# A change to a kernel

A Trainium2 kernel in raw Bass. Each change is traced through the code before it is run; then its result is given, and at the end why.

## The inputs

The reference program's inputs, by name, type and shape:

~~~text
x: float32 [6250, 128]
src: int32 [100000]
dst: int32 [100000]
edge_attr_16: float32 [100000, 16]
edge_attr_64: float32 [100000, 64]
edge_type_16: int32 [100000]
edge_weight: float32 [100000]
node_vec: float32 [6250]
L0_gnn_W_rel: float32 [3, 16, 128, 128]
L0_gnn_b_rel: float32 [3, 128]
L0_gnn_W_loop: float32 [3, 128, 128]
L0_gnn_W_gat: float32 [3, 128, 128]
L0_gnn_attn_l: float32 [3, 4, 32]
L0_gnn_attn_r: float32 [3, 4, 32]
L0_gnn_b_gat: float32 [3, 128]
L0_gnn_W_fuse: float32 [256, 128]
L0_gnn_b_fuse: float32 [128]
L0_gnn_W_gate: float32 [129, 128]
L0_gnn_b_gate: float32 [128]
L1_gnn_W1: float32 [128, 128]
L1_gnn_b1: float32 [128]
L1_gnn_g1: float32 [128]
L1_gnn_bt1: float32 [128]
L1_gnn_We1: float32 [256, 128]
L1_gnn_be1: float32 [128]
L1_gnn_We2: float32 [128, 1]
L1_gnn_be2: float32 [1]
L1_gnn_Wn1: float32 [128, 128]
L1_gnn_bn1: float32 [128]
L1_gnn_Wn2: float32 [128, 1]
L1_gnn_bn2: float32 [1]
L1_gnn_Wg: float32 [256, 128]
L1_gnn_bg: float32 [128]
L1_gnn_g2: float32 [128]
L1_gnn_bt2: float32 [128]
L2_gnn_W_lin: float32 [128, 128]
L2_gnn_W_edge: float32 [128, 16]
L2_gnn_att_src: float32 [1, 4, 32]
L2_gnn_att_dst: float32 [1, 4, 32]
L2_gnn_att_edge: float32 [1, 4, 32]
L2_gnn_bias: float32 [128]
L2_gnn_ln_gamma: float32 [128]
L2_gnn_ln_beta: float32 [128]
L3_gnn_Wt: float32 [1, 64]
L3_gnn_bt: float32 [64]
L3_gnn_Wq1: float32 [128, 128]
L3_gnn_bq1: float32 [128]
L3_gnn_Wk1: float32 [128, 128]
L3_gnn_bk1: float32 [128]
L3_gnn_Wv1: float32 [128, 128]
L3_gnn_bv1: float32 [128]
L3_gnn_We1: float32 [128, 128]
L3_gnn_Wskip1: float32 [128, 128]
L3_gnn_bskip1: float32 [128]
L3_gnn_Wq2: float32 [128, 128]
L3_gnn_bq2: float32 [128]
L3_gnn_Wk2: float32 [128, 128]
L3_gnn_bk2: float32 [128]
L3_gnn_Wv2: float32 [128, 128]
L3_gnn_bv2: float32 [128]
L3_gnn_We2: float32 [128, 128]
L3_gnn_Wskip2: float32 [128, 128]
L3_gnn_bskip2: float32 [128]
~~~

## The kernel

This version passes the check below. Parts that the changes do not touch are left out, as marked.

~~~python
from contextlib import ExitStack
import concourse.bass as bass
from concourse import mybir
F32 = mybir.dt.float32
BF16 = mybir.dt.bfloat16
I32 = mybir.dt.int32
U32 = mybir.dt.uint32
ALU = mybir.AluOpType
ACT = mybir.ActivationFunctionType
AX = mybir.AxisListType.X
P = 128
NODES, EDGES, D = 6250, 100000, 128
RELS, HEADS, DH = 16, 4, 32
NBINS = -(-NODES // P)
LAST = NODES - (NBINS - 1) * P
NB = 7
NSTEPS = NBINS // NB
# ... lines 18 to 21 left out
GPS = 4
ST = GPS * GT
NGROUPS = (EDGES + NBINS * (GE - 1)) // GE
NSUPER = -(-NGROUPS // GPS)
NGROUPS = NSUPER * GPS
NTILES = NGROUPS * GT
SLOTS = NTILES * P
RING = 4
REC = 64 + 16 + 4
SOURCE, PLACE, TYPE, WEIGHT = 80, 81, 82, 83
# ... lines 32 to 37 stand in the diff
class Chain:
    def __init__(self, engine, sem, start=0):
        self.engine, self.sem, self.start, self.n = engine, sem, start, 0
    def link(self, ins):
        ins.then_inc(self.sem, 1)
        self.n += 1
        self.engine.wait_ge(self.sem, self.start + self.n)
# ... lines 45 to 51 left out
    def until(self, mark):
        self.engine.wait_ge(self.sem, self.start + mark)
    def catch_up(self):
        if self.n:
            self.engine.wait_ge(self.sem, self.start + self.n)
    def end(self, per):
        assert self.n == per, self.n
def hold(engine, sem, value):
    if not isinstance(value, int) or value > 0:
        engine.wait_ge(sem, value)
def park(engine):
    engine.nop(nofuse=True)
def steps(engine, count, step):
    step(0)
    with engine.Fori(1, count) as t:
        step(t)
def bins_of(t):
    return bass.ds(t * NB, NB)
# ... lines 70 to 73 left out
def over_bins(vec):
    return vec[:, :].unsqueeze(1).to_broadcast([P, NB, D])
def load_row(sp, tile, vec, loaded):
    sp.dma_start(tile[:, :], vec.partition_broadcast(P)).then_inc(loaded, 16)
class Pass:
# ... lines 79 to 92 left out
    def buffer(self, name, shape=(P, NB, D), dt=F32):
        return self.stack.enter_context(self.g.nc.sbuf_tensor(f"{self.name}_{name}", list(shape), dt))
    def gathers_before(self, slots=RING):
        before = list(self.g.seen)
# ... lines 97 to 99 left out
    def semaphore(self, name):
        self.used.append(self.stack.enter_context(self.g.nc.semaphore(f"{self.name}_{name}")))
        return self.used[-1]
def flip(pe, g, src, tile_ready, ready, flipped):
    pe.wait_ge(tile_ready, ready)
    for j in range(NB):
        ins = pe.transpose(g.bank[0][:, j * D:(j + 1) * D], src[:, j, :], g.ident[:, :])
    ins.then_inc(flipped, 1)
def keep_flipped(act, g, dst, flipped, value, kept):
    act.wait_ge(flipped, value)
    act.activation(flat(dst), g.bank[0][:, 0:NB * D], ACT.Copy).then_inc(kept, 1)
def product(pe, g, bank, pairs, made):
    for j in range(NB):
        for n, (tT, w) in enumerate(pairs):
            ins = pe.matmul(g.bank[bank][:, j * D:(j + 1) * D], tT[:, j, :], w,
                            start=n == 0, stop=n == len(pairs) - 1)
    ins.then_inc(made, 1)
def bank_tiles(g, n):
    return g.bank[n][:, 0:NB * D].rearrange("p (b c) -> p b c", c=D)
def normalise(v, c, tile, square, stat, variance_ready, deviation_ready, value):
    def wide(col):
        return stat[:, col, :].unsqueeze(2).to_broadcast([P, NB, D])
# ... lines 122 to 134 left out
def attended(v, c, g, t, tile, denom):
    z = g.acc[:, bins_of(t), D:D + ZW].rearrange("p b (h z) -> p b h z", h=HEADS)
    c.link(v.tensor_scalar(denom[:, :, :], z[:, :, :, DH], 1e-16, None, ALU.add))
    c.link(v.reciprocal(denom[:, :, :], denom[:, :, :]))
    c.link(v.tensor_tensor(heads_of(tile[:, :, :]), z[:, :, :, 0:DH],
                           denom[:, :, :].unsqueeze(3).to_broadcast([P, NB, HEADS, DH]), ALU.mult))
ATTENDED_LINKS = 3
def node_scores(v, c, zrow, prod, weights, out):
    z = zrow[:, :, :].rearrange("p b (h z) -> p b h z", h=HEADS)[:, :, :, 0:DH]
    w = weights[:, :].rearrange("p (h c) -> p h c", h=HEADS).unsqueeze(1).to_broadcast([P, NB, HEADS, DH])
# ... lines 145 to 150 left out
def attention_sources(g, name, inp, w_z, flip_w, w_src, w_dst, layer=None):
    a, nc = g.a, g.nc
    rel = layer is not None
    with Pass(g, name) as p:
        wz_in, wz = p.buffer("wz_in", (P, D)), p.buffer("wz", (P, D))
        asrc, adst = p.buffer("asrc", (P, D)), p.buffer("adst", (P, D))
        cur, curT, prod = p.buffer("cur"), p.buffer("curT"), p.buffer("prod")
# ... lines 158 to 176 stand in the diff
                sp.dma_start(wz_in[:, :], w_z).then_inc(loaded, 16)
                load_row(sp, asrc, w_src, loaded)
                load_row(sp, adst, w_dst, loaded)
                if rel:
                    sp.dma_start(w_rel[:, :, :], a["L0_gnn_W_rel"][layer].rearrange("r d o -> d r o")
                                 ).then_inc(loaded, 16)
# ... lines 183 to 217 stand in the diff
                weight = wz_in
                if flip_w:
                    pe.transpose(g.bank[1][:, 0:D], wz_in[:, :], g.ident[:, :]).then_inc(wflip, 1)
                    pe.wait_ge(wkept, 1)
                    weight = wz
                def step(t):
                    if rel:
# ... lines 225 to 228 left out
                    pe.wait_ge(kept, t + 1)
                    hold(pe, z_kept, t)
                    product(pe, g, 1, [(curT, weight[:, :])], z_made)
                    if not rel:
                        return
# ... lines 234 to 240 stand in the diff
                                                w_rel[:, r:r + 4, :].rearrange("p r c -> p (r c)"),
                                                start=True, stop=True)
                            ins.then_inc(rel_made, 1)
                steps(pe, NSTEPS, step)
            @block.scalar
            def _(act):
                if flip_w:
                    act.wait_ge(wflip, 1)
                    act.activation(wz[:, :], g.bank[1][:, 0:D], ACT.Copy).then_inc(wkept, 1)
                def step(t):
                    hold(act, rel_made if rel else z_made, t * (2 * NB if rel else 1))
# ... lines 252 to 266 stand in the diff
            def _(v):
                c = Chain(v, chain)
                clear_sums(v, c, g)
                v.wait_ge(loaded, n_loads)
                PER = 6
                def step(t):
# ... lines 273 to 277 left out
                    ins = node_scores(v, d, zrow, prod, asrc, zv[:, :, :, DH])
                    ins.then_inc(rows_ready, 1)
                    v.wait_ge(rows_ready, t + 1)
                    d.link(node_scores(v, d, zrow, prod, adst, er[:, :, :]))
# ... lines 282 to 286 left out
                    v.tensor_tensor(part[2], er[:, :, :], part[1], ALU.subtract).then_inc(dst_kept, 1)
                    d.end(PER)
                    if rel:
                        v.wait_ge(loop_made, t + 1)
                        v.tensor_tensor(g.acc[:, bins_of(t), 0:D], bank_tiles(g, 0), over_bins(b_rel), ALU.add
# ... lines 292 to 299 stand in the diff
    gated, last = layer == 0, layer == 2
    with Pass(g, f"close0{layer}") as p:
        w_fuse, b_gat, b_fuse = p.buffer("w_fuse", (P, 2, D)), p.buffer("b_gat", (P, D)), p.buffer("b_fuse", (P, D))
        w_gate, b_gate, w_tw = p.buffer("w_gate", (P, D)), p.buffer("b_gate", (P, D)), p.buffer("w_tw", (P, D))
        rel, gat, hc = p.buffer("rel"), p.buffer("gat"), p.buffer("hc")
        relT, gatT, denom = p.buffer("relT"), p.buffer("gatT"), p.buffer("denom", (P, NB, HEADS))
        stat, square = p.buffer("stat", (P, 4, NB)), p.buffer("square")
        loaded, tile_ready, flipped, kept = (p.semaphore("weights_in"), p.semaphore("tile_ready"), p.semaphore("flipped"),
# ... lines 308 to 314 stand in the diff
        with nc.Block() as block:
            @block.sync
            def _(sp):
                sp.dma_start(w_fuse[:, :, :], a["L0_gnn_W_fuse"].rearrange("(k p) c -> p k c", k=2)
                             ).then_inc(loaded, 16)
                load_row(sp, b_gat, a["L0_gnn_b_gat"][layer], loaded)
                load_row(sp, b_fuse, a["L0_gnn_b_fuse"], loaded)
# ... lines 322 to 327 stand in the diff
                pe.wait_ge(loaded, 96)
                def step(t):
                    hold(pe, kept, F * t)
                    flip(pe, g, rel, tile_ready, 2 * t + 1, flipped)
                    pe.wait_ge(kept, F * t + 1)
                    flip(pe, g, gat, tile_ready, 2 * t + 2, flipped)
                    pe.wait_ge(kept, F * t + 2)
                    hold(pe, hc_kept, t)
                    product(pe, g, 1, [(relT, w_fuse[:, 0, :]), (gatT, w_fuse[:, 1, :])], made)
                    if gated:
                        flip(pe, g, hc, hc_kept, t + 1, flipped)
# ... lines 339 to 341 left out
                steps(pe, NSTEPS, step)
            @block.scalar
            def _(act):
                def step(t):
# ... lines 346 to 348 left out
                    if gated:
# ... lines 350 to 352 left out
                        act.activation(flat(gat), flat(rel), ACT.Sigmoid).then_inc(gate_made, 1)
                    if last:
                        deviation(act, stat, variance_ready, t + 1, deviation_ready)
                steps(act, NSTEPS, step)
            @block.vector
            def _(v):
# ... lines 359 to 362 left out
                PER = ATTENDED_LINKS + (2 + NORM_LINKS if last else 1) + (1 if gated else 0)
                def step(t):
                    d = Chain(v, chain, t * PER + 1)
                    hold(v, flipped, F * t)
                    v.tensor_scalar(rel[:, :, :], g.acc[:, bins_of(t), 0:D], 1.0, None, ALU.mult
# ... lines 368 to 371 left out
                    v.tensor_tensor(hc[:, :, :], bank_tiles(g, 1), over_bins(b_fuse), ALU.add
                                    ).then_inc(hc_kept, 1)
                    v.wait_ge(hc_kept, t + 1)
                    if gated:
                        v.wait_ge(made, M * t + 2)
                        v.tensor_tensor(rel[:, :, :], bank_tiles(g, 2), over_bins(b_gate), ALU.add
                                        ).then_inc(gate_in, 1)
# ... lines 379 to 384 stand in the diff
                        d.link(v.tensor_scalar(g.x[:, bins_of(t), :], hc[:, :, :], 1.0, None, ALU.mult))
                    else:
                        d.link(v.tensor_scalar(g.h[:, bins_of(t), :], hc[:, :, :], 0.0, None, ALU.max))
                    d.end(PER)
                steps(v, NSTEPS, step)
def gated_sources(g):
    a, nc = g.a, g.nc
    with Pass(g, "source1") as p:
# ... lines 393 to 395 left out
        cur, curT, square, stat = p.buffer("cur"), p.buffer("curT"), p.buffer("square"), p.buffer("stat", (P, 4, NB))
        hc, row = p.buffer("hc"), p.buffer("row", (P, NB, 2 * D + 1))
        loaded, nv_zero, tile_ready, flipped, kept = (p.semaphore("weights_in"), p.semaphore("node_vec_cleared"),
                                                      p.semaphore("tile_ready"), p.semaphore("flipped"), p.semaphore("kept"))
        made, bank_read, rows_ready, rows_out, chain = (p.semaphore("product_made"), p.semaphore("product_read"),
                                                        p.semaphore("rows_ready"), p.semaphore("rows_out"),
                                                        p.semaphore("chain"))
        a_kept, h_ready = p.semaphore("a_kept"), p.semaphore("h_ready")
        variance_ready, deviation_ready = p.semaphore("variance_ready"), p.semaphore("deviation_ready")
        with nc.Block() as block:
            @block.sync
            def _(sp):
# ... lines 408 to 411 left out
                full = (NBINS - 1) * P
                sp.wait_ge(nv_zero, 1)
                sp.dma_start(nv[:, 0:NBINS - 1], a["node_vec"][0:full].rearrange("(b p) -> p b", p=P),
                             allow_slow_non_contiguous=True).then_inc(loaded, 16)
                sp.dma_start(nv[0:LAST, NBINS - 1:NBINS], a["node_vec"][full:NODES].unsqueeze(1)
                             ).then_inc(loaded, 16)
                tab = g.table1.rearrange("(b p) c -> p b c", p=P)
                def step(t):
                    sp.wait_ge(rows_ready, t + 1)
                    park(sp)
                    sp.wait_ge(a_kept, t + 1)
                    park(sp)
                    sp.dma_start(tab[:, bins_of(t), :], row[:, :, :]).then_inc(rows_out, 16)
                steps(sp, NSTEPS, step)
                sp.wait_ge(rows_out, 16 * NSTEPS)
            @block.tensor
            def _(pe):
# ... lines 429 to 440 left out
                steps(pe, NSTEPS, step)
            @block.scalar
            def _(act):
                def step(t):
# ... lines 445 to 450 left out
                    hold(act, rows_out, 16 * t)
                    act.activation(row[:, :, D:2 * D], bank_tiles(g, 2), ACT.Copy).then_inc(a_kept, 1)
                steps(act, NSTEPS, step)
            @block.vector
            def _(v):
# ... lines 456 to 460 left out
                def step(t):
# ... lines 462 to 473 left out
                    hold(v, rows_out, 16 * t)
                    v.tensor_copy(row[:, :, 0:D], hc[:, :, :])
                    v.tensor_tensor(row[:, :, 2 * D], nv[:, bins_of(t)], nv[:, bins_of(t)], ALU.max
                                    ).then_inc(rows_ready, 1)
# ... lines 478 to 483 left out
                steps(v, NSTEPS, step)
def gated_close(g):
    a, nc = g.a, g.nc
    with Pass(g, "close1") as p:
# ... lines 488 to 490 left out
        gin, gate, square, stat = p.buffer("gin"), p.buffer("gate"), p.buffer("square"), p.buffer("stat", (P, 4, NB))
        loaded, tile_ready, flipped, kept = (p.semaphore("weights_in"), p.semaphore("tile_ready"), p.semaphore("flipped"),
                                             p.semaphore("kept"))
        made, gate_in, gate_made, chain = (p.semaphore("product_made"), p.semaphore("gate_in"), p.semaphore("gate_made"),
                                           p.semaphore("chain"))
        variance_ready, deviation_ready = p.semaphore("variance_ready"), p.semaphore("deviation_ready")
        with nc.Block() as block:
# ... lines 498 to 504 left out
            def _(pe):
# ... lines 506 to 514 left out
                steps(pe, NSTEPS, step)
            @block.scalar
            def _(act):
# ... lines 518 to 525 left out
                steps(act, NSTEPS, step)
            @block.vector
            def _(v):
# ... lines 529 to 549 left out
                steps(v, NSTEPS, step)
def edge_attention_close(g):
    a, nc = g.a, g.nc
    with Pass(g, "close2") as p:
        bias, gamma, beta = (p.buffer(n, (P, D)) for n in ("bias", "gamma", "beta"))
        y, low, square, stat = p.buffer("y"), p.buffer("low"), p.buffer("square"), p.buffer("stat", (P, 4, NB))
        denom = p.buffer("denom", (P, NB, HEADS))
        loaded, low_ready, low_made, chain = (p.semaphore("weights_in"), p.semaphore("low_ready"), p.semaphore("low_made"),
                                              p.semaphore("chain"))
        variance_ready, deviation_ready = p.semaphore("variance_ready"), p.semaphore("deviation_ready")
        with nc.Block() as block:
# ... lines 561 to 566 left out
            def _(act):
# ... lines 568 to 572 left out
                steps(act, NSTEPS, step)
            @block.vector
            def _(v):
# ... lines 576 to 593 left out
                steps(v, NSTEPS, step)
def conv_sources(g, k, inp):
    a, nc = g.a, g.nc
    with Pass(g, f"source3{k}") as p:
# ... lines 598 to 600 left out
        cur, curT, qs, row = p.buffer("cur"), p.buffer("curT"), p.buffer("qs"), p.buffer("row", (P, NB, D + ZW))
        loaded, tile_ready, flipped, kept = (p.semaphore("weights_in"), p.semaphore("tile_ready"), p.semaphore("flipped"),
                                             p.semaphore("kept"))
        made, taken, rows_ready, rows_out, chain = (p.semaphore("product_made"), p.semaphore("products_taken"),
                                                    p.semaphore("rows_ready"), p.semaphore("rows_out"), p.semaphore("chain"))
        with nc.Block() as block:
            @block.sync
            def _(sp):
# ... lines 609 to 611 left out
                tab = g.table3.rearrange("(b p) c -> p b c", p=P)
                def step(t):
                    sp.wait_ge(rows_ready, t + 1)
                    park(sp)
                    sp.dma_start(tab[:, bins_of(t), :], row[:, :, :]).then_inc(rows_out, 16)
                steps(sp, NSTEPS, step)
                sp.wait_ge(rows_out, 16 * NSTEPS)
            @block.tensor
            def _(pe):
                pe.wait_ge(loaded, 128)
                def step(t):
# ... lines 623 to 625 left out
                    for bank, n in ((1, "k"), (2, "v"), (3, "q"), (0, "skip")):
                        product(pe, g, bank, [(curT, w[n][:, :])], made)
                steps(pe, NSTEPS, step)
            @block.scalar
            def _(act):
# ... lines 631 to 633 left out
                steps(act, NSTEPS, step)
            @block.vector
            def _(v):
# ... lines 637 to 643 left out
                def step(t):
# ... lines 645 to 650 left out
                    v.tensor_tensor(rz, heads_of(bank_tiles(g, 2)), bv, ALU.add).then_inc(rows_ready, 1)
# ... lines 652 to 660 left out
def conv_close(g, last):
    nc = g.nc
    with Pass(g, f"close3{int(last)}") as p:
        y, square, stat = p.buffer("y"), p.buffer("square"), p.buffer("stat", (P, 4, NB))
        denom = p.buffer("denom", (P, NB, HEADS))
        chain, variance_ready, deviation_ready = (p.semaphore("chain"), p.semaphore("variance_ready"),
                                                  p.semaphore("deviation_ready"))
        written = p.semaphore("result_written")
        PER = ATTENDED_LINKS + (3 + NORM_LINKS if last else 1)
        with nc.Block() as block:
            if last:
# ... lines 672 to 675 left out
                def _(sp):
                    sp.wait_ge(chain, NSTEPS * PER)
                    full = (NBINS - 1) * P
                    sp.dma_start(g.out[0:full, :].rearrange("(b p) c -> p b c", p=P), g.x[:, 0:NBINS - 1, :]
                                 ).then_inc(written, 16)
                    sp.dma_start(g.out[full:NODES, :], g.x[0:LAST, NBINS - 1, :]).then_inc(written, 16)
# ... lines 682 to 697 left out
def superblocks(engine, step):
    def full(q, s):
# ... lines 700 to 711 left out
def superblock_pairs(engine, step):
# ... lines 713 to 715 left out
    full = (NSUPER - 1) // RING
# ... lines 717 to 761 left out
def attention_edges(g, name, table, index, scored_edges=False, conv=None):
# ... lines 763 to 767 left out
    with Pass(g, name) as p:
# ... lines 769 to 793 left out
        (ring_kept, onehot_made, onehot_flipped, flipped_kept, dst_spread, parts_made, parts_flipped, parts_kept,
         scores_spread, group_scanned, max_made, max_spread, arg_made, weight_made, rate_made, rows_weighted,
         sums_made, sums_taken, chain, cleared) = (p.semaphore(n) for n in (
# ... lines 797 to 815 left out
        with nc.Block() as block:
# ... lines 817 to 946 left out
            def _(act):
# ... lines 948 to 953 left out
                def step(n, m, o):
                    if n:
# ... lines 956 to 959 left out
                        if conv is not None:
                            onehotT = wideT[s][:, :, :].rearrange("p t c -> p (t c)")
                            act.activation(onehotT, flip_b[:, :], ACT.Copy).then_inc(flipped_kept, 1)
# ... lines 963 to 985 left out
            def _(v):
# ... lines 987 to 995 left out
                def convolve_half(n, half, c):
# ... lines 997 to 1000 left out
                    v.wait_ge(half_ready, 2 * u + half + 1)
# ... lines 1002 to 1162 left out
def gated_edges(g):
    a, nc = g.a, g.nc
    W = 2 * D + 1
    with Pass(g, "edges1") as p:
# ... lines 1167 to 1177 left out
        rel, half_pi = p.buffer("rel", (P, ST)), p.buffer("half_pi", (P, 1))
# ... lines 1179 to 1185 left out
        (ring_kept, onehot_made, onehot_flipped, flipped_kept, dst_spread, dot_made, gate_made, rows_weighted,
         sums_made, sums_taken, chain, loaded, angle_made, cos_made, feat_flipped, featT_kept) = (
             p.semaphore(n) for n in (
# ... lines 1189 to 1193 left out
        with nc.Block() as block:
# ... lines 1195 to 1199 left out
            def _(sp):
# ... lines 1201 to 1211 left out
                def store(q, s):
                    u = q * 2 + s
                    sp.wait_ge(featT_kept, u + 1)
                    park(sp)
                    sp.dma_start(g.edge_feat[:, bass.ds(u * (ST * P), ST * P)], featT[:, s, :]
# ... lines 1217 to 1229 left out
            def _(pe):
                def step(n, o):
                    if n:
# ... lines 1233 to 1239 left out
                        bins.append(load_bin(pe, g, u, 1))
                    if o:
                        sum_group(o, 0)
                    if n:
                        bins.append(load_bin(pe, g, u, 2))
                    if o:
                        sum_group(o, 1)
                    if n:
                        bins.append(load_bin(pe, g, u, 3))
                    if n:
                        pe.wait_ge(flipped_kept, u + 1)
                        hold(pe, dot_made, u)
                        for j in range(ST):
                            ins = pe.matmul(dst_b[:, j * P:(j + 1) * P], flippedT[:, j, :],
                                            g.dst[:, bass.ds(bins[j // GT], 1), :].rearrange("p b c -> p (b c)"),
# ... lines 1255 to 1278 left out
            def _(act):
                act.wait_ge(loaded, 64)
                act.wait_ge(chain, 1)
                def step(n, o):
# ... lines 1283 to 1287 left out
                    act.activation(flippedT[:, :, :].rearrange("p t c -> p (t c)"), flip_b[:, :], ACT.Copy
# ... lines 1289 to 1295 left out
                    act.activation(featT[:, s, :], feat_b[:, :], ACT.Copy).then_inc(featT_kept, 1)
# ... lines 1297 to 1301 left out
            def _(v):
# ... lines 1303 to 1310 left out
                def take(o, k, bins):
                    u = number(o)
                    v.wait_ge(sums_made, GPS * u + k + 1)
                    acc = sums[:, bass.ds(bins[k], 1), :].rearrange("p b c -> p (b c)")
                    v.tensor_tensor(acc, acc, sum_b[k % 2], ALU.add).then_inc(sums_taken, 1)
                    v.wait_ge(sums_taken, GPS * u + k + 1)
                def step(n, o):
                    if o:
# ... lines 1319 to 1321 left out
                        v.tensor_tensor(rh, rh, gate[:, :].unsqueeze(2).to_broadcast([P, ST, D]), ALU.mult
                                        ).then_inc(rows_weighted, 1)
                        bins = load_bins(v, g, u)
                    if n:
# ... lines 1326 to 1329 left out
                        c.link(v.tensor_tensor(rel[:, :], rows[s][:, :, 2 * D], g.rel_t[:, tiles_of(u)],
                                               ALU.subtract))
                        c.link(v.tensor_tensor(angle[:, :, :], rel[:, :].unsqueeze(2).to_broadcast(wide),
                                               wt[:, :].unsqueeze(1).to_broadcast(wide), ALU.mult))
                        c.link(v.tensor_tensor(angle[:, :, :], angle[:, :, :],
                                               bt[:, :].unsqueeze(1).to_broadcast(wide), ALU.add))
# ... lines 1336 to 1355 left out
                    if n:
                        c.link(v.scalar_tensor_tensor(ra, ra, 0.0, we2[:, :].unsqueeze(1).to_broadcast([P, ST, D]),
# ... lines 1358 to 1369 left out
def program(nc, a, out):
    ctx = ExitStack()
    with ctx:
        def sb(name, shape, dt=F32):
            return ctx.enter_context(nc.sbuf_tensor(name, shape, dt))
# ... lines 1375 to 1377 left out
        def sem(name):
            counter[0] += 1
            return ctx.enter_context(nc.semaphore(f"{name}_{counter[0]}"))
        bank = [ctx.enter_context(nc.psum_tensor(f"bank{i}", [P, 1024], F32)) for i in range(4)]
        rec = dram("rec", [SLOTS, REC])
        bins_d = dram("bins_d", [NGROUPS])
        table0 = dram("table0", [NBINS * P * RELS, D + ZW])
        table1 = dram("table1", [NBINS * P, 2 * D + 1])
        table2 = dram("table2", [NBINS * P, ZW])
        table3 = dram("table3", [NBINS * P, D + ZW])
        edge_feat = dram("edge_feat", [P, NTILES * P])
        score_d = dram("score_d", [P, NTILES * HEADS])
# ... lines 1390 to 1392 left out
        before = sb("before", [P, P])
# ... lines 1394 to 1400 left out
        acc = sb("acc", [P, NBINS, D + ZW])
# ... lines 1402 to 1409 left out
        edge_score = sb("edge_score", [P, NTILES, HEADS])
        bin_row = sb("bin_row", [1, NGROUPS], I32)
        tw_mean = sb("tw_mean", [P, 1])
        with ExitStack() as ph:
# ... lines 1414 to 1419 left out
            with nc.Block() as block:
# ... lines 1421 to 1426 left out
                def _(sp):
                    full = (NBINS - 1) * P
                    sp.dma_start(x[:, 0:NBINS - 1, :], a["x"][0:full, :].rearrange("(b p) c -> p b c", p=P)
                                 ).then_inc(counted, 16)
                    sp.wait_ge(padded, 1)
                    sp.dma_start(x[0:LAST, NBINS - 1, :], a["x"][full:NODES, :]).then_inc(counted, 16)
                    sp.wait_ge(counted, 32)
                @block.vector
                def _(v):
# ... lines 1436 to 1456 left out
                    digit_i, digit, other = (ph.enter_context(nc.sbuf_tensor(f"digit{n}", [P, P], dt))
                                             for n, dt in enumerate((I32, F32, F32)))
                    v.tensor_copy(digit_of[:, 0, :], place1[:, 0:16])
                    v.tensor_copy(digit_of[:, 1, :], place0[:, 0:16])
                    c.link(v.tensor_scalar(digit_i[:, :], c_i[:, :], 4, None, ALU.arith_shift_right))
                    c.link(v.tensor_scalar(digit[:, :], digit_i[:, :], float(DIGITS), None, ALU.add))
                    c.link(v.tensor_scalar(other[:, :], digit[:, :], row[:, 0:1], None, ALU.is_equal))
                    c.link(v.tensor_scalar(digit_i[:, :], c_i[:, :], 15, None, ALU.bitwise_and))
# ... lines 1465 to 1471 stand in the diff
                    c.link(ins)
        with ExitStack() as ph:
            def tb(name, shape, dt=F32):
                return ph.enter_context(nc.sbuf_tensor(name, shape, dt))
            room = acc[:, :, :].rearrange("p b c -> p (b c)")
# ... lines 1477 to 1484 left out
            ngr_i, last = tb("ngr_i", [P, NBINS], I32), tb("last", [P, NBINS])
# ... lines 1486 to 1498 left out
            with nc.Block() as block:
                @block.sync
                def _(sp):
# ... lines 1502 to 1507 left out
                    for at in range(0, ZR, ZC):
                        m = min(ZC, ZR - at)
                        sp.dma_start(flat[:, at:at + m], zeros[:, 0:m]).then_inc(zeroed, 16)
# ... lines 1511 to 1515 left out
                    sp.dma_start(bin_row[:, :], bins_d.bitcast(I32).unsqueeze(0)).then_inc(bins_in, 16)
# ... lines 1517 to 1523 left out
                def _(v):
# ... lines 1525 to 1538 left out
                    with v.Fori(0, NBINS) as b:
                        d = Chain(v, chain, b * 2 + first)
                        d.link(v.tensor_scalar(hit, ebin[:, :], place0[0:EP, bass.ds(b, 1)], None, ALU.is_equal))
                        d.link(v.tensor_reduce(total[0:EP, 0:1], hit, AX, ALU.add))
                        v.tensor_scalar(counts[:, bass.ds(b, 1)], total[0:EP, 0:1], 1.0, None, ALU.mult
# ... lines 1544 to 1546 left out
                    v.tensor_scalar(tw_mean[:, :], bank[0][:, 512:513], 1.0 / EDGES, None, ALU.mult)
                    v.tensor_copy(offs[:, :], bank[0][:, 64:64 + NBINS])
                    c.link(v.tensor_scalar(ngr_i[:, :], bank[0][:, 0:NBINS], float(GE - 1), None, ALU.add))
                    c.link(v.tensor_scalar(ngr_i[:, :], ngr_i[:, :], 8, None, ALU.arith_shift_right))
                    c.link(v.tensor_copy(ngr[:, :], ngr_i[:, :]))
                    c.link(v.tensor_tensor_scan(last[:, :], ones[:, 0:NBINS], ngr[:, :], 0.0, ALU.mult, ALU.add))
                    c.link(v.tensor_tensor(ngr[:, :], last[:, :], ngr[:, :], ALU.subtract))
# ... lines 1554 to 1556 left out
                    c.link(v.tensor_tensor(gcmp[:, :, :], last[0:110, :].unsqueeze(1).to_broadcast([110, GPS, NBINS]),
                                           gnum[:, :].unsqueeze(2).to_broadcast([110, GPS, NBINS]), ALU.is_le))
# ... lines 1559 to 1562 left out
                    with v.Fori(0, NBINS) as b:
                        d = Chain(v, chain, b * 4 + second)
                        d.link(v.tensor_scalar(hit, ebin[:, :], place0[0:EP, bass.ds(b, 1)], None, ALU.is_equal))
                        d.link(v.tensor_tensor_scan(run, ones[0:EP, 0:1].to_broadcast([EP, EC]), hit, 0.0,
                                                    ALU.mult, ALU.add))
                        d.link(v.scalar_tensor_tensor(gain, run, offs[0:EP, bass.ds(b, 1)], hit, ALU.add, ALU.mult))
# ... lines 1569 to 1576 left out
                    for h in range(HEADS):
                        at = h * (GPS + 1) + 1
                        ins = v.tensor_scalar(going[:, :, at:at + GPS], new_bin[:, :].rearrange("p (u k) -> p u k", k=GPS),
# ... lines 1580 to 1582 left out
                def _(pe):
                    pe.wait_ge(counted, NBINS)
                    pe.matmul(bank[0][:, 0:NBINS], ones[0:EP, :], counts[:, :], start=True, stop=True)
                    pe.matmul(bank[0][:, 64:64 + NBINS], before[0:EP, :], counts[:, :], start=True, stop=True)
                    pe.matmul(bank[0][:, 512:513], ones[:, :], wsum[:, :], start=True, stop=True).then_inc(summed, 1)
# ... lines 1588 to 1600 left out
            with nc.Block() as block:
                @block.sync
                def _(sp):
                    def load(q, s):
                        k = q * 2 + s
                        hold(sp, attrs_packed, (k - 1) * 2)
                        sp.dma_start(a64[:, s, :], v64[:, bass.ds(k * CH * 64, CH * 64)]).then_inc(attrs_in[s], 16)
                        sp.dma_start(a16[:, s, :], v16[:, bass.ds(k * CH * 16, CH * 16)]).then_inc(attrs_in[s], 16)
# ... lines 1609 to 1614 left out
                def _(act):
                    def pack(q, s):
# ... lines 1617 to 1619 left out
                        act.activation(r[:, :, 0:64], a64[:, s, :].rearrange("p (t c) -> p t c", c=64), ACT.Copy
                                       ).then_inc(attrs_packed, 1)
                        act.activation(r[:, :, 64:80], a16[:, s, :].rearrange("p (t c) -> p t c", c=16), ACT.Copy
# ... lines 1623 to 1629 left out
                def _(v):
                    def pack(q, s):
# ... lines 1632 to 1634 left out
                        v.tensor_scalar(r[:, :, 80:84], meta[:, bass.ds(k * CH, CH), :], 1.0, None, ALU.mult
                                        ).then_inc(meta_packed, 1)
                        v.tensor_tensor(slots[:, s * CH:(s + 1) * CH], slot_u[:, bass.ds(k * CH, CH)],
                                        slot_u[:, bass.ds(k * CH, CH)], ALU.max).then_inc(meta_packed, 1)
# ... lines 1639 to 1644 left out
                def _(pool):
                    def scatter(q, s):
# ... lines 1647 to 1649 left out
                        park(pool)
                        for j in range(CH):
                            pool.indirect_dma_start(
                                out=rec, out_offset=bass.IndirectOffsetOnAxis(
# ... lines 1654 to 1660 left out
        with ExitStack() as ph:
            def tb(name, shape, dt=F32):
                return ph.enter_context(nc.sbuf_tensor(name, shape, dt))
            CG = 10
            CT = CG * GT
# ... lines 1666 to 1676 left out
            with nc.Block() as block:
                @block.sync
                def _(sp):
                    sp.dma_start(w_edge[:, :], a["L2_gnn_W_edge"]).then_inc(weights_in, 16)
                    sp.dma_start(att_e[:, :], a["L2_gnn_att_edge"].rearrange("a h c -> (h c) a")).then_inc(weights_in, 16)
                    def load(q, s):
                        k = q * 2 + s
                        hold(sp, taken, k - 1)
                        sp.dma_start(buf[:, s, :].rearrange("p (g r) -> p g r", g=CG),
                                     rv[:, bass.ds(k * CG, CG), :]).then_inc(records_in[s], 16)
# ... lines 1687 to 1692 left out
                    sp.dma_start(score_d, edge_score[:, :, :].rearrange("p t h -> p (t h)")).then_inc(score_out, 16)
                    sp.wait_ge(score_out, 16)
                @block.tensor
                def _(pe):
                    pe.wait_ge(fold_made, 1)
                    pe.matmul(bank[0][:, 0:HEADS * 16], ones[:, :], wmask[:, :, :].rearrange("p h k -> p (h k)"),
                              start=True, stop=True).then_inc(folded, 1)
                @block.vector
                def _(v):
                    v.wait_ge(weights_in, 32)
                    c = Chain(v, chain)
                    c.link(v.tensor_tensor(wmask[:, :, :], w_edge[:, :].unsqueeze(1).to_broadcast([P, HEADS, 16]),
                                           headmask[:, :].unsqueeze(2).to_broadcast([P, HEADS, 16]), ALU.mult))
# ... lines 1706 to 1708 left out
                    c.link(v.tensor_copy(wfold[:, :, :], bank[0][:, 0:HEADS * 16].rearrange("p (h k) -> p h k", k=16)))
                    def take(q, s):
                        k = q * 2 + s
                        r = buf[:, s, :].rearrange("p (t r) -> p t r", r=REC)
                        at = bass.ds(k * CT, CT)
# ... lines 1714 to 1716 left out
                        v.tensor_scalar(src_idx[:, at], r[:, :, SOURCE], 1.0, None, ALU.mult)
                        v.scalar_tensor_tensor(rel_idx[:, at], r[:, :, SOURCE], float(RELS), r[:, :, TYPE], ALU.mult, ALU.add)
                        v.tensor_scalar(places[:, at], r[:, :, PLACE], 1.0, None, ALU.mult)
                        v.tensor_scalar(rel_t[:, at], r[:, :, WEIGHT], 1.0, None, ALU.mult)
                        d.link(v.tensor_tensor(prod[:, :, :, :], r[:, :, 64:80].unsqueeze(2).to_broadcast([P, CT, HEADS, 16]),
                                               wfold[:, :, :].unsqueeze(1).to_broadcast([P, CT, HEADS, 16]), ALU.mult))
                        park(v)
                        v.tensor_reduce(edge_score[:, at, :], prod[:, :, :, :], AX, ALU.add).then_inc(taken, 1)
# ... lines 1725 to 1737 left out
        g.nc, g.a, g.out, g.sem, g.bank, g.rec, g.edge_feat = nc, a, out, sem, bank, rec, edge_feat
        g.table0, g.table1, g.table2, g.table3 = table0, table1, table2, table3
# ... lines 1740 to 1742 left out
        g.places, g.rel_t, g.edge_score, g.bin_row, g.tw_mean = places, rel_t, edge_score, bin_row, tw_mean
        g.src_idx, g.score_d, g.seen = src_idx, score_d, [0] * RING
        g.gathered = [sem(f"gathered{s}") for s in range(RING)]
        for layer in range(3):
# ... lines 1747 to 1761 left out
        conv_close(g, last=False)
        conv_sources(g, 2, h)
        attention_edges(g, "edges32", table3, src_idx, conv=2)
        conv_close(g, last=True)
# ... lines 1766 to 1787 left out
~~~

## The check

Each version is built for the chip and then run in the instruction-level simulator with its race detector on. The run must end, and the outputs must be finite and agree with the reference within bounds. A version can fail by a data race, a semaphore race, a deadlock, NaN or inf, wrong values, a read of memory that it has not written, or a refusal by the build. The simulator fills memory that was never written with NaN and refuses most reads of bytes that still belong to an earlier tile.

## Change 1, to the kernel above

~~~diff
--- before.py
+++ after.py
@@ -32,6 +32,7 @@
 HZ = DH + 1
 ZW = HEADS * HZ
 BIG = 1e30
+MASKED = 1e25
 DIGITS = 16
 LN_EPS = 1e-5
 TWO_PI = 6.283185307179586
@@ -158,19 +159,25 @@
         zrow, er = p.buffer("zrow", (P, NB, ZW)), p.buffer("er", (P, NB, HEADS))
         if rel:
             w_rel, w_loop = p.buffer("w_rel", (P, RELS, D)), p.buffer("w_loop", (P, D))
-            b_rel, relbuf = p.buffer("b_rel", (P, D)), p.buffer("relbuf", (P, 2, RELS * D))
+            b_rel, half_row = p.buffer("b_rel", (P, D)), RELS // 2 * (D + ZW)
+            idle = (g.x if layer else g.h)[:, :, :].rearrange("p b c -> p (b c)")
+            typed = [idle[:, n * half_row:(n + 1) * half_row] for n in range(3)]
+            typed.append(p.buffer("typed_rows3", (P, half_row))[:, :])
+            typed = [tile.rearrange("p (r c) -> p r c", c=D + ZW) for tile in typed]
         loaded, wflip, wkept = p.semaphore("weights_in"), p.semaphore("weight_flipped"), p.semaphore("weight_kept")
         tile_ready, flipped, kept = p.semaphore("tile_ready"), p.semaphore("flipped"), p.semaphore("kept")
         z_made, z_kept, rows_ready = p.semaphore("z_made"), p.semaphore("z_kept"), p.semaphore("rows_ready")
         dst_kept, rows_out, chain = p.semaphore("dst_kept"), p.semaphore("rows_out"), p.semaphore("chain")
         loop_made, loop_kept, score_in = p.semaphore("loop_made"), p.semaphore("loop_kept"), p.semaphore("score_in")
         rel_made, even_kept, odd_kept = p.semaphore("rel_made"), p.semaphore("even_kept"), p.semaphore("odd_kept")
-        rel_out = [p.semaphore(f"rel_out{s}") for s in range(2)]
+        even_read, odd_read = p.semaphore("even_read"), p.semaphore("odd_read")
+        even_out = [p.semaphore(f"even_out{s}") for s in range(2)]
+        odd_out = [p.semaphore(f"odd_out{s}") for s in range(2)]
         uses = [NB - NB // 2, NB // 2]
         n_loads = 16 * (6 if rel else 3)
         zv = zrow[:, :, :].rearrange("p b (h z) -> p b h z", h=HEADS)
-        def slot_free(engine, t, j):
-            hold(engine, rel_out[j % 2], (t * uses[j % 2] + j // 2) * 16)
+        def slot_free(engine, out, t, j):
+            hold(engine, out[j % 2], (t * uses[j % 2] + j // 2) * 16)
         with nc.Block() as block:
             @block.sync
             def _(sp):
@@ -183,35 +190,34 @@
                     sp.dma_start(w_loop[:, :], a["L0_gnn_W_loop"][layer]).then_inc(loaded, 16)
                     load_row(sp, b_rel, a["L0_gnn_b_rel"][layer], loaded)
                 if rel:
-                    tab = g.table0.rearrange("(b p r) c -> p b r c", p=P, r=RELS)
+                    tab = g.table0.rearrange("(b p r) c -> p b (r c)", p=P, r=RELS)
                 else:
                     tab = g.table2.rearrange("(b p) c -> p b c", p=P)
                 def step(t):
-                    sp.wait_ge(rows_ready, t + 1)
-                    park(sp)
                     if not rel:
+                        sp.wait_ge(rows_ready, t + 1)
+                        park(sp)
                         sp.dma_start(tab[:, bins_of(t), :], zrow[:, :, :]).then_inc(rows_out, 16)
                         return
                     for j in range(NB):
-                        sp.dma_start(tab[:, bass.ds(t * NB + j, 1), :, D:D + ZW].rearrange("p b r c -> p (b r) c"),
-                                     zrow[:, j, :].unsqueeze(1).to_broadcast([P, RELS, ZW])).then_inc(rows_out, 16)
-                    for j in range(NB):
+                        at = bass.ds(t * NB + j, 1)
                         sp.wait_ge(even_kept, t * NB + j + 1)
                         park(sp)
+                        sp.dma_start(tab[:, at, 0:half_row].rearrange("p b c -> p (b c)"),
+                                     typed[j % 2].rearrange("p r c -> p (r c)")).then_inc(even_out[j % 2], 16)
                         sp.wait_ge(odd_kept, t * NB + j + 1)
                         park(sp)
-                        sp.dma_start(tab[:, bass.ds(t * NB + j, 1), :, 0:D].rearrange("p b r c -> p (b r) c"),
-                                     relbuf[:, j % 2, :].rearrange("p (r c) -> p r c", r=RELS)
-                                     ).then_inc(rel_out[j % 2], 16)
-                if not rel:
-                    sp.dma_start(g.edge_score[:, :, :].rearrange("p t h -> p (t h)"), g.score_d).then_inc(score_in, 16)
+                        sp.dma_start(tab[:, at, half_row:2 * half_row].rearrange("p b c -> p (b c)"),
+                                     typed[2 + j % 2].rearrange("p r c -> p (r c)")).then_inc(odd_out[j % 2], 16)
                 steps(sp, NSTEPS, step)
                 if not rel:
                     sp.wait_ge(score_in, 16)
-                sp.wait_ge(rows_out, 16 * (NBINS if rel else NSTEPS))
-                if rel:
+                if not rel:
+                    sp.wait_ge(rows_out, 16 * NSTEPS)
+                else:
                     for s in range(2):
-                        sp.wait_ge(rel_out[s], 16 * NSTEPS * uses[s])
+                        sp.wait_ge(even_out[s], 16 * NSTEPS * uses[s])
+                        sp.wait_ge(odd_out[s], 16 * NSTEPS * uses[s])
             @block.tensor
             def _(pe):
                 pe.wait_ge(loaded, n_loads)
@@ -234,7 +240,7 @@
                     product(pe, g, 0, [(curT, w_loop[:, :])], loop_made)
                     for j in range(NB):
                         for half in range(2):
-                            hold(pe, odd_kept if half else even_kept, t * NB + j)
+                            hold(pe, odd_read if half else even_read, t * NB + j)
                             for q in range(2):
                                 r = half * 8 + q * 4
                                 ins = pe.matmul(g.bank[2 + half][:, q * 512:(q + 1) * 512], curT[:, j, :],
@@ -252,15 +258,19 @@
                     keep_flipped(act, g, curT, flipped, t + 1, kept)
                     act.wait_ge(z_made, t + 1)
                     hold(act, dst_kept, t)
-                    hold(act, rows_out, 16 * t * (NB if rel else 1))
+                    hold(act, odd_kept if rel else rows_out, t * (NB if rel else 16))
                     act.activation(zv[:, :, :, 0:DH].rearrange("p b h z -> p (b h) z"),
                                    g.bank[1][:, 0:NB * D].rearrange("p (k z) -> p k z", z=DH), ACT.Copy
                                    ).then_inc(z_kept, 1)
                     if rel:
                         for j in range(NB):
                             act.wait_ge(rel_made, t * 2 * NB + 2 * j + 1)
-                            slot_free(act, t, j)
-                            act.activation(relbuf[:, j % 2, 0:1024], g.bank[2][:, :], ACT.Copy
+                            slot_free(act, even_out, t, j)
+                            act.activation(typed[j % 2][:, :, 0:D], g.bank[2][:, :].rearrange("p (r c) -> p r c", c=D),
+                                           ACT.Copy).then_inc(even_read, 1)
+                            act.wait_ge(rows_ready, t + 1)
+                            act.activation(typed[j % 2][:, :, D:D + ZW],
+                                           zrow[:, j, :].unsqueeze(1).to_broadcast([P, RELS // 2, ZW]), ACT.Copy
                                            ).then_inc(even_kept, 1)
                 steps(act, NSTEPS, step)
             @block.vector
@@ -292,8 +302,12 @@
                                         ).then_inc(loop_kept, 1)
                         for j in range(NB):
                             v.wait_ge(rel_made, t * 2 * NB + 2 * j + 2)
-                            slot_free(v, t, j)
-                            v.tensor_copy(relbuf[:, j % 2, 1024:2048], g.bank[3][:, :]).then_inc(odd_kept, 1)
+                            slot_free(v, odd_out, t, j)
+                            v.tensor_copy(typed[2 + j % 2][:, :, 0:D], g.bank[3][:, :].rearrange("p (r c) -> p r c", c=D)
+                                          ).then_inc(odd_read, 1)
+                            v.tensor_copy(typed[2 + j % 2][:, :, D:D + ZW],
+                                          zrow[:, j, :].unsqueeze(1).to_broadcast([P, RELS // 2, ZW])
+                                          ).then_inc(odd_kept, 1)
                 steps(v, NSTEPS, step)
 def relational_close(g, layer):
     a, nc = g.a, g.nc
@@ -308,7 +322,7 @@
                                              p.semaphore("kept"))
         made, gate_in, gate_made, chain = (p.semaphore("product_made"), p.semaphore("gate_in"), p.semaphore("gate_made"),
                                            p.semaphore("chain"))
-        hc_kept = p.semaphore("hc_kept")
+        hc_kept, x_in = p.semaphore("hc_kept"), p.semaphore("x_in")
         variance_ready, deviation_ready = p.semaphore("variance_ready"), p.semaphore("deviation_ready")
         F = 3 if gated else 2
         M = 2 if gated else 1
@@ -322,6 +336,12 @@
                 sp.dma_start(w_gate[:, :], a["L0_gnn_W_gate"][0:D, :]).then_inc(loaded, 16)
                 load_row(sp, w_tw, a["L0_gnn_W_gate"][D, :], loaded)
                 load_row(sp, b_gate, a["L0_gnn_b_gate"], loaded)
+                if last:
+                    full = (NBINS - 1) * P
+                    sp.dma_start(g.x[:, 0:NBINS - 1, :], a["x"][0:full, :].rearrange("(b p) c -> p b c", p=P)
+                                 ).then_inc(x_in, 16)
+                    sp.dma_start(g.x[0:LAST, NBINS - 1, :], a["x"][full:NODES, :]).then_inc(x_in, 16)
+                    sp.wait_ge(x_in, 32)
                 sp.wait_ge(loaded, 96)
             @block.tensor
             def _(pe):
@@ -379,6 +399,7 @@
                         v.wait_ge(gate_made, t + 1)
                         d.link(v.tensor_tensor(hc[:, :, :], hc[:, :, :], gat[:, :, :], ALU.mult))
                     if last:
+                        v.wait_ge(x_in, 32)
                         d.link(v.scalar_tensor_tensor(hc[:, :, :], hc[:, :, :], 0.0, g.x[:, bins_of(t), :],
                                                       ALU.max, ALU.add))
                         normalise(v, d, hc, square, stat, variance_ready, deviation_ready, t + 1)
@@ -1465,7 +1486,7 @@
                     c.link(v.tensor_scalar(digit[:, :], digit_i[:, :], float(DIGITS + 16), None, ALU.add))
                     c.link(v.tensor_scalar(digit[:, :], digit[:, :], row[:, 0:1], None, ALU.is_equal))
                     c.link(v.tensor_tensor(other[:, :], other[:, :], digit[:, :], ALU.add))
-                    c.link(v.tensor_scalar(other[:, :], other[:, :], -1e15, None, ALU.mult))
+                    c.link(v.tensor_scalar(other[:, :], other[:, :], -MASKED, None, ALU.mult))
                     for j in range(HEADS):
                         ins = v.scalar_tensor_tensor(sel[:, j, :], ones[:, :], parts[0][:, j:j + 1], other[:, :],
                                                      ALU.mult, ALU.add)
~~~

### Trace

1. The diff, hunk by hunk.
 - Constants: `MASKED = 1e25` is added.
 - `attention_sources` buffers: `relbuf` goes. `typed` has four half rows, three inside `g.x` or `g.h` and one new buffer. `rel_out` gives way to `even_out`, `odd_out`, `even_read` and `odd_read`. `slot_free` takes the semaphore list.
 - Sync engine: the `table0` view becomes `p b (r c)`, with two DMAs per j. The zrow broadcast DMA goes, and so does the load of `g.edge_score` from `g.score_d`. The end waits are rewritten.
 - PE: its holds move to `even_read`/`odd_read`.
 - ScalarE: it holds on `odd_kept` and does two copies per j.
 - VectorE: it does two copies per j, `odd_read` then `odd_kept`.
 - `relational_close`: `x_in` is added, with a reload of `g.x` in the last layer and a wait before the residual.
 - Setup: `-1e15` becomes `-MASKED`.

2. Does the scratch fit inside the idle tensor? `half_row` = 8 * (128 + 132) = 2080 elements. Three of them end at 6240. A node tensor holds 49 * 128 = 6272 elements per partition, as `g.x[:, 0:NBINS - 1, :]` and `bins_of` show. The slices are in range and disjoint. The fourth is 8320 bytes, and `relbuf`, at 2 * 2048 * 4 = 16384 bytes, is gone, so space shrinks.

3. Is the table row layout kept? Node row r occupies 260 elements, product at 0:128 and z at 128:260. `tab[:, at, 0:half_row]` covers relations 0 to 7 and the second slice 8 to 15. PE half 0 gives r = 0..7 in bank tensor 2, half 1 gives r = 8..15 in tensor 3. Each typed row gets `0:D` from PSUM and `D:D + ZW` from zrow, so every byte stored has a writer.

4. May the slots be rewritten too soon? At t = 0, j = 0 and 1, `hold` on 0 does nothing. At j = 2 ScalarE needs `even_out[0]` >= 16, the whole of the j = 0 store. At t = 3, j = 5, VectorE needs `odd_out[1]` >= (9 + 2) * 16 = 176, which is the 11 earlier odd-j stores. At t = 6, j = 6 the bound is (24 + 3) * 16 = 432. The end waits are 16 * 7 * 4 = 448 and 16 * 7 * 3 = 336, matching 28 and 21 stores. Each slot has one DMA in flight per semaphore, so the Trainium skill's DMA warning about two DMAs sharing a count does not bite.

5. Does `even_kept`, raised only by the second ScalarE copy, cover the first? The Trainium skill's PSUM page gives ScalarE and VectorE strict FIFO queues, and `gated_sources` stores a row built by `v.tensor_copy(row[:, :, 0:D], hc[:, :, :])` with the increment on the next instruction only. Both copies write disjoint columns, and the DMA waits on the later one. The order holds, and the same holds for `odd_kept`.

6. PSUM: PE rewrites tensor 2 for (t, j) after `even_read` >= t * NB + j. At t = 0, j = 1 that is 1, the first read. At t = 6, j = 6 it is 48, all earlier reads. The z copy that follows does not touch PSUM. No bank overlap arises, and `rel_made` reaches 2j + 1 or 2j + 2 before each reader.

7. Who reads and rewrites zrow? ScalarE writes z columns and later reads zrow after `act.wait_ge(rows_ready, t + 1)`, so the score columns from VectorE are there. The next rewrite by ScalarE holds `odd_kept` >= 7t and `dst_kept` >= t, while its own reads are covered by its wait on `z_made`: PE makes that product only after `kept`, which ScalarE's later `curT` copy raises. VectorE rewrites its score column from z data that ScalarE writes after its own step t copies. The z_kept wait in VectorE is in left-out lines 273 to 277. The rows cannot be stored by a DMA any longer, so dropping the `rows_out` hold loses nothing.

8. Can the relational pass stall? At t = 0 the `rows_ready` that ScalarE needs comes from VectorE's scores, which depend on z_kept, already raised before the j loop. VectorE then waits `loop_made`, which PE raises before the relation matmuls. The sync engine only follows the kept counts. The t = 6 trip is the same shape. No cycle is visible.

9. Is `g.x` free as scratch in layers 1 and 2? Layer 0 takes `g.h`, which `relational_close` later writes whole. Later layers overwrite `g.x`, and the last close reloads it with 32 increments before `v.wait_ge(x_in, 32)`. Partitions 106 to 127 of bin 48 keep finite scratch (columns 6144 to 6239) and belong to no node. Other readers of `g.x` in left-out lines cannot be checked.

10. The mask: `other * -1e25` stays finite in fp32. Whether a cancellation against another 1e15 exists is in left-out lines, as are the values of `parts[0]`. The printed lines decide nothing here.

11. Who raises `score_in`? With `layer` None the pass still runs `if not rel:` then `sp.wait_ge(score_in, 16)` after `steps(sp, NSTEPS, step)`. The only printed increment was on `sp.dma_start(g.edge_score[...], g.score_d).then_inc(score_in, 16)`, which is removed. The new sync body in the non-relational case issues the weight loads on `loaded` and the zrow stores on `rows_out`: neither touches `score_in`. The semaphore is made inside this `Pass`, so no other pass raises it. The ScalarE body is printed in full with nothing on it; the few left-out PE and VectorE lines belong to step preambles and score arithmetic, and the passing count of 16 was already met by the removed DMA alone.

12. Is the non-relational branch reached? `table2` is filled only by `g.table2.rearrange("(b p) c -> p b c", p=P)` in this branch, and `edge_attention_close` exists for that layer. After trip t = 6 the sync engine waits for 16 while `score_in` stays 0, so its block never ends. The missing reload could also leave `edge_score` wrong, but that is past the stall.

13. Ranking: the unmet wait holds on every schedule, once the pass for `table2` runs. The earlier relational passes show no race in the printed lines, and the mask constant is only a possible later error in values. The forecast is that the simulator stops with the sync engine stuck on `score_in`.

Verdict before the run: it deadlocks (chance of passing: 3 in 100).

### Result

The version deadlocked.

~~~text
DeadlockException: Deadlock detected!
simulate(): machine quiescent with 5 timeline(s) still parked — deadlock:
  The program has branches, so an instruction said to be still to come may never run.
  Core 0: SP is stuck at I-21440 (EventSemaphore, just after kernel.py:200): source2_score_in (Sem242) is 0 and must be >= 16. Nothing found on this core adds to it under that name.
  Core 0: PL is stuck at I-21618 (EventSemaphore, just before kernel.py:92): barrier_Pool_Activation_PE_DVE_SP_gather (Sem96) is 3 and must be >= 4. SP I-21615 (Drain) would add 1, but comes 2 instructions after I-21440, where SP is stuck; 68 more instructions would add to it.
  Core 0: DVE is stuck at I-21614 (EventSemaphore): barrier_Pool_Activation_PE_DVE_SP_release (Sem97) is 0 and must be >= 1. PL I-21619 (EventSemaphore, just before kernel.py:92) would add 4, but comes 1 instruction after I-21618, where PL is stuck; 17 more instructions would add to it.
  Core 0: PE is stuck at I-21612 (EventSemaphore): barrier_Pool_Activation_PE_DVE_SP_release (Sem97) is 0 and must be >= 1. PL I-21619 (EventSemaphore, just before kernel.py:92) would add 4, but comes 1 instruction after I-21618, where PL is stuck; 17 more instructions would add to it.
  Core 0: ACT is stuck at I-21610 (EventSemaphore): barrier_Pool_Activation_PE_DVE_SP_release (Sem97) is 0 and must be >= 1. PL I-21619 (EventSemaphore, just before kernel.py:92) would add 4, but comes 1 instruction after I-21618, where PL is stuck; 17 more instructions would add to it.
~~~

## Trying a fix

Step 11 found this fault: SP stands at kernel.py:200 because source2_score_in (Sem242) is 0 and must be >= 16, and nothing adds to it. The reload of g.edge_score from g.score_d must return, since dropping the wait alone would leave edge_score unrestored.

~~~diff
--- before.py
+++ after.py
@@ -210,4 +210,6 @@
                         sp.dma_start(tab[:, at, half_row:2 * half_row].rearrange("p b c -> p (b c)"),
                                      typed[2 + j % 2].rearrange("p r c -> p (r c)")).then_inc(odd_out[j % 2], 16)
+                if not rel:
+                    sp.dma_start(g.edge_score[:, :, :].rearrange("p t h -> p (t h)"), g.score_d).then_inc(score_in, 16)
                 steps(sp, NSTEPS, step)
                 if not rel:
~~~

The restored DMA adds the 16 that SP waits for, so the block can end and the other four engines leave the barrier. It stands where the passing kernel had it, adds no buffer and touches no other count. The run had already reached source2, past the relational sources. What remains open is values: the new mask of 1e25 and the scratch in g.x meet left-out lines. That risk seems small. Chance of passing: 90 in 100.

The patched version passed the check.

The run confirms the cause and the patch, which was not run on a chip: the reload of `g.edge_score` and its increment stand before `steps` again, and the program ends with outputs within bounds. This cures the fault. It adds no other order and gives up only the removal of that reload. No run tested `MASKED` or the scratch in `g.x` and `g.h` alone, so neither is proven by itself. The message puts SP just after `kernel.py:200`, not at it: line 200 is the `zrow` store, and the stuck wait on `score_in` is line 214, after `steps`. What overwrites `g.edge_score` before this pass stands in left-out lines, so the printed code does not show that dropping the wait alone would give wrong values.

## Why change 1 failed

A wait needs an increment that can reach it; the rule comes from the code and the message. Before the change, one DMA in the same `if not rel:` branch both reloaded `g.edge_score` and supplied the count, so the wait after `steps` was always met.

A chip would hang too, though this is not run: the Trainium skill's page on debugging hangs names unsatisfiable semaphore waits as a cause.

The trace in hindsight. The forecast before the run was right, and step 11 decided it by listing what could raise `score_in` and finding nothing. Step 7 rested on left-out lines for VectorE's wait on `z_kept`; step 9 left other readers of `g.x` open, and step 10 left the effect of `MASKED` open. The patched version keeps the typed rows, the scratch in `g.x` and `g.h`, and `-MASKED`, so its pass closes those doubts for this check only. The possibly wrong `edge_score` of step 12 was never seen in a run, because the stall came first and the patched version reloads it.

To carry over. When a change removes or moves an instruction that raises a semaphore, see that the increments that still stand can meet every wait that stays, in each branch that runs it, also one that the rewrite was not aimed at.
